# A change to a kernel

A Trainium2 kernel in raw Bass. Each change is traced through the code before it is run; then its result is given, and at the end why.

## The inputs

The reference program's inputs, by name, type and shape:

~~~text
x: float32 [1250, 1024]
src: int32 [21250]
dst: int32 [21250]
edge_weight: float32 [21250]
L0_gnn_bias: float32 [1024]
L1_gnn_rms_w: float32 [1024]
L1_gnn_W_down: float32 [1024, 256]
L1_gnn_Wl: float32 [256, 256]
L1_gnn_Wr: float32 [256, 256]
L1_gnn_att: float32 [4, 64]
L1_gnn_W_up: float32 [256, 1024]
L2_gnn_W: float32 [1024, 1024]
L2_gnn_b: float32 [1024]
L3_gnn_W_self0: float32 [1024, 1024]
L3_gnn_W_neigh0: float32 [1024, 1024]
L3_gnn_b0: float32 [1024]
L3_gnn_W_self1: float32 [1024, 1024]
L3_gnn_W_neigh1: float32 [1024, 1024]
L3_gnn_b1: float32 [1024]
~~~

## The kernel

This version passes the check below. Parts that the changes do not touch are left out, as marked.

~~~python
from contextlib import ExitStack
import concourse.bass as bass
from concourse import mybir
DT = mybir.dt
F32, F32R, I32 = DT.float32, DT.float32r, DT.int32
ALU = mybir.AluOpType
ACT = mybir.ActivationFunctionType
AX = mybir.AxisListType
P = 128
NODES, EDGES = 1250, 21250
FEAT, HID, HEADS = 1024, 256, 4
HEAD_DIM = HID // HEADS
# ... lines 13 to 19 left out
SUB = 55
SUBS = -(-NODES // SUB)
# ... lines 22 to 39 left out
KH = HID // P
QUADS = SUB_TILES // QUAD
# ... lines 42 to 48 left out
class Memory:
# ... lines 50 to 55 left out
    def sem(self, name):
        self.named.append(self.ctx.enter_context(self.nc.semaphore(f"{self.stage}_{name}")))
        return self.named[-1]
    def sems(self, name, n=2):
        return [self.sem(f"{name}{i}") for i in range(n)]
# ... lines 61 to 63 left out
    def clear(self):
        numbers = sorted(sem.num for sem in self.named)
        ends = [n for n in numbers if n + 1 not in numbers]
        if self.gathered:
            low = min(sem.num for sem in self.gathered)
# ... lines 69 to 72 left out
def setup(nc, io, g, edge_fields):
    with ExitStack() as ctx:
# ... lines 75 to 100 left out
        ranges_loaded, att_loaded, made, ident_step = (
            m.sem(n) for n in "ranges_loaded att_loaded made ident_step".split())
        found_ready, found_turned, most_ready, most_turned = (
            m.sem(n) for n in "found_ready found_turned most_ready most_turned".split())
        one_ready, row_made, fields_landed = m.sem("one_ready"), m.sem("row_made"), m.sem("fields_landed")
# ... lines 106 to 113 left out
        def _(pool):
            pool.iota(iota_i[:, :], pattern=[[1, ROWS]], base=0, channel_multiplier=0).then_inc(made, 1)
            pool.iota(row_i[:, :], pattern=[[0, 1]], base=0, channel_multiplier=1).then_inc(made, 1)
            pool.iota(node_i[:, :], pattern=[[SUB, SUBS]], base=0, channel_multiplier=1).then_inc(made, 1)
# ... lines 118 to 127 left out
        def _(act):
            act.wait_ge(one_ready, 1)
            for part in range(2):
                nc.scalar.activation(g["counts_t"][:, part * BLOCKS // 2:(part + 1) * BLOCKS // 2, :],
                                     g["one"][:, :].unsqueeze(2).to_broadcast([P, BLOCKS // 2, ROWS]), ACT.Copy,
# ... lines 133 to 136 left out
        def _(dve):
# ... lines 138 to 151 left out
            nc.vector.tensor_copy(sub_nodes[:, 0, :],
                                  iota_i[:, 0:SUB * SUBS].rearrange("p (b n) -> p b n", n=SUB)[:, :, 0])
            dve.drain()
            nc.vector.tensor_scalar(cell_nodes[:, 1, :], cell_nodes[:, 0, :], float(CELL - 1), None, ALU.add)
            nc.vector.tensor_scalar(sub_nodes[:, 1, :], sub_nodes[:, 0, :], float(SUB - 1), None, ALU.add)
            nc.vector.tensor_scalar(starts[:, 1, :], starts[:, 0, :], float(GROUP), None, ALU.add)
            nc.vector.tensor_scalar(fine_starts[:, 1, :], fine_starts[:, 0, :], float(FINE), None, ALU.add)
            nc.vector.tensor_scalar(g["cell_base"][:, :], row[:, :], float(CELL), None, ALU.mult)
            dve.drain()
            nc.vector.tensor_scalar(starts[:, 0, :], starts[:, 0, :], -1.0, FAR_EDGE, ALU.mult, ALU.add)
            nc.vector.tensor_scalar(fine_starts[:, 0, :], fine_starts[:, 0, :], -1.0, FAR_EDGE, ALU.mult, ALU.add)
# ... lines 163 to 167 left out
            def find(nodes, hit, spans, starts, count, groups):
                wide = [P, count, groups]
                nc.vector.tensor_tensor(hit[:, 0], nodes[:, 1, :].unsqueeze(2).to_broadcast(wide),
                                        spans[:, 0, :].unsqueeze(1).to_broadcast(wide), ALU.is_ge)
                nc.vector.tensor_tensor(hit[:, 1], nodes[:, 0, :].unsqueeze(2).to_broadcast(wide),
                                        spans[:, 1, :].unsqueeze(1).to_broadcast(wide), ALU.is_le)
                dve.drain()
                nc.vector.tensor_tensor(hit[:, 0], hit[:, 0], hit[:, 1], ALU.mult)
                dve.drain()
                nc.vector.tensor_tensor(hit[:, 1], hit[:, 0], starts[:, 1, :].unsqueeze(1).to_broadcast(wide),
                                        ALU.mult)
                nc.vector.tensor_tensor(hit[:, 0], hit[:, 0], starts[:, 0, :].unsqueeze(1).to_broadcast(wide),
                                        ALU.mult)
# ... lines 181 to 192 left out
            nc.vector.tensor_scalar(cell_first[:, :], most[0][:, :], -1.0, FAR_EDGE, ALU.mult, ALU.add)
# ... lines 194 to 196 left out
            nc.vector.tensor_scalar(g["cell_row"][:, :], cell_first[:, :], 1.0 / GROUP, None, ALU.mult)\
# ... lines 198 to 206 left out
            nc.vector.tensor_scalar(lower[:, :], row[:, :], float(PART), -float(PART), ALU.is_ge, ALU.mult)
            nc.vector.tensor_scalar(g["part_sign"][:, 0:1], row[:, :], float(PART), -1.0, ALU.is_lt, ALU.mult)
            nc.vector.tensor_scalar(g["part_sign"][:, 1:2], row[:, :], float(PART), -1.0, ALU.is_ge, ALU.mult)
            nc.vector.tensor_scalar(g["pick"][:, :, :],
                                    g["iota"][:, 0:QUADS * HEADS].unsqueeze(2).to_broadcast([P, QUADS * HEADS, PART]),
                                    row[:, :], None, ALU.is_equal)
            dve.drain()
            nc.vector.tensor_scalar(g["node"][:, :], g["node"][:, :], lower[:, :], 1.0, ALU.add, ALU.add)
            nc.vector.tensor_scalar(held_row[:, 0:1], row[:, :], lower[:, :], None, ALU.add)
            dve.drain()
            nc.vector.tensor_scalar(held_row[:, 1:2], held_row[:, 0:1], float(SUB), None, ALU.is_lt)
            dve.drain()
            nc.vector.tensor_scalar(g["node"][:, :], g["node"][:, :], held_row[:, 1:2], -1.0, ALU.mult, ALU.add)
            dve.drain()
            nc.vector.tensor_scalar(g["far_node"][:, :], g["node"][:, :], -BIG_ROOT, None, ALU.mult)
            dve.wait_ge(att_loaded, 16)
            for h in range(HEADS):
                k, r = h // 2, h % 2 * PART
                nc.vector.tensor_copy(g["att_rows"][r:r + PART, k, HEADS + h:HEADS + h + 1], att[r:r + PART, k:k + 1])
            dve.wait_ge(most_turned, 2)
            nc.vector.tensor_scalar(edge_limits[:, 0:SUBS], most_t[0][:, 0:SUBS], -1.0, FAR_EDGE, ALU.mult,
                                    ALU.add)
# ... lines 229 to 240 left out
            for n, window in enumerate((CELL_VIEW, WINDOW)):
                nc.vector.tensor_scalar(rounds[:, n:n + 1], rounds[:, n:n + 1], 1.0 / window, 0.5 - 0.5 / window,
                                        ALU.mult, ALU.add)
# ... lines 244 to 261 left out
def clear_weights(nc, g, part):
    span = slice(part * WEIGHT_BATCHES // 2, (part + 1) * WEIGHT_BATCHES // 2)
    return nc.scalar.activation(g["weights_held"][0:CELL_COLS, span, :],
                                g["one"][0:CELL_COLS, :].unsqueeze(2)
                                .to_broadcast([CELL_COLS, WEIGHT_BATCHES // 2, BATCH * P]), ACT.Copy, scale=0.0)
def load_table(nc, g, function):
    nc.scalar.activation(g["table_loaded"][:, :], g["one"][:, :], function)
def build_graph(nc, g, edge_fields, wt_d, w_hi, w_lo, xt_first, xt_d):
# ... lines 270 to 274 left out
    with nc.Fori(0, rounds), ExitStack() as ctx:
# ... lines 276 to 290 left out
        next_landed, row_moved = m.sem("next_landed"), m.sem("row_moved")
        m.gathered = [next_landed]
        key_made, part_made, fields_turned, weight_turned, weight_kept = (
            m.sem(n) for n in "key_made part_made fields_turned weight_turned weight_kept".split())
        src_ready, key_ready, weighted_ready, counted, cells_done, added, weight_out = (
            m.sem(n) for n in "src_ready key_ready weighted_ready counted cells_done added weight_out".split())
        degrees_summed, rooted, weight_stored, counts_stored = (
            m.sem(n) for n in "degrees_summed rooted weight_stored counts_stored".split())
        raw_ready = m.sems("raw_ready", KB)
        first_ready = m.sem("first_ready")
        block = m.block(gpsimd_works=True)
        @block.gpsimd
        def _(pool):
            nc.gpsimd.tensor_scalar(g["cell_row"][:, :], g["cell_row"][:, :], CELL_VIEW // GROUP, None, ALU.add)\
# ... lines 305 to 336 left out
        def _(dve):
            nc.vector.memset(ones[:, :].bitcast(F32), 1.0)
            nc.vector.tensor_scalar(src_high[:, :], fields[:, :, 1], 7, None, ALU.logical_shift_right)
            nc.vector.tensor_scalar(key, fields[:, :, 0], g["cell_base"][0:CELLS, :], float(BLOCKS),
                                    ALU.subtract, ALU.mult)
            dve.drain()
            nc.vector.tensor_scalar(fields[:, :, 1], fields[:, :, 1], P - 1, None, ALU.bitwise_and)
            nc.vector.tensor_tensor(key, key, src_high[:, :], ALU.add).then_inc(key_made, 1)
# ... lines 345 to 352 left out
            def make_hot(b):
                s, tiles = b % 2, slice(b * BATCH, (b + 1) * BATCH)
                for hot, held, width, ready in ((src_hot[s], edge_src, P, src_ready),
# ... lines 356 to 362 left out
                    nc.vector.tensor_tensor(
                        hot[:, :, :], g["iota"][:, 0:width].unsqueeze(1).to_broadcast(wide),
                        held[:, tiles, :].rearrange("p g t -> p (g t)").unsqueeze(2).to_broadcast(wide),
                        ALU.is_equal).then_inc(ready, 1)
            def add_counts(b):
# ... lines 368 to 370 left out
                nc.vector.tensor_tensor(held, count_ps[b % 2][:, :].rearrange("p (n a) -> p a n", a=BLOCKS),
                                        held.bitcast(F32), ALU.add).then_inc(added, 1)
            def add_weights(b):
                held = g["weights_held"][0:CELL_COLS, b, :]
                dve.wait_ge(cells_done, b + 1)
                nc.vector.tensor_tensor(held, weight_ps[b % 2][:, :], held, ALU.add).then_inc(weight_out, 1)
# ... lines 377 to 388 left out
            nc.vector.tensor_scalar(g["inverse"][:, :], g["degree"][:, :], 1.0, None, ALU.max)
            dve.drain()
            nc.vector.reciprocal(g["inverse"][:, :], g["inverse"][:, :])
            dve.wait_ge(rooted, 2)
            nc.vector.reciprocal(g["root"][:, :], g["root"][:, :])
# ... lines 394 to 484 left out
class WeightSplit:
    def __init__(self, m, name, dram, width, blocks=KB, scale=None):
# ... lines 487 to 492 left out
        self.raw_free = m.sem(f"{name}_raw_free")
        self.hi_ready = m.sem(f"{name}_hi_ready")
# ... lines 495 to 506 left out
    def low(self, dve, nc):
        for k in range(self.blocks):
            dve.wait_ge(self.hi_ready, k + 1)
            scale = 1.0 if self.scale is None else self.scale[:, k:k + 1]
            nc.vector.scalar_tensor_tensor(out=self.lo[:, k, :], in0=self.raw[:, k % self.slots, :], scalar=scale,
                                           in1=self.hi[:, k, :].bitcast(F32), op0=ALU.mult,
# ... lines 513 to 515 left out
def product(nc, out, hi, lo, split, width=FEAT):
    step = min(width, HALF)
    for k in range(split.blocks):
        split.wait(nc.tensor, k)
        for t, (x, w) in enumerate(((hi, split.hi), (hi, split.lo), (lo, split.hi))):
            for a in range(0, width, step):
                last = nc.tensor.matmul(out[:, a:a + step], x[:, k, :], w[:, k, a:a + step],
                                        start=(k == 0 and t == 0),
                                        stop=(k == split.blocks - 1 and t == 2))
    return last
class Norm:
    def __init__(self, m):
# ... lines 528 to 530 left out
        self.var_ready, self.std_ready = m.sem("ln_var_ready"), m.sem("ln_std_ready")
# ... lines 532 to 535 left out
    def program(self, dve, nc, out, x, n):
# ... lines 537 to 541 left out
        nc.vector.reciprocal(self.rstd[:, :], self.rstd[:, :])
        dve.drain()
        return nc.vector.tensor_scalar(out, x, self.mean_var[:, 0:1], self.rstd[:, :], ALU.subtract,
                                       ALU.mult)
def front_stage(nc, g, io, w_hi, w_lo, xt_first, x1_d, xl_d, xr_d, loop_d, best, summed, first_src, dst_wide):
    EARLY, CLEAR, LAST_FILL = BLOCKS - 3, 4, 48
    LAST_ROW, OWN_ROWS = (BLOCKS - 1) * P, 56
    with ExitStack() as ctx:
# ... lines 550 to 569 left out
        loop_score = m.sb("loop_score", [P, 2, HEADS])
# ... lines 571 to 582 left out
        s = {n: m.sem(n) for n in names.split()}
# ... lines 584 to 586 left out
        def own_messages(engine, first, end, heads):
            for h in heads:
                own_xl = bass.AP(xl_d.tensor, first * SUB * HID + h * HEAD_DIM,
                                 [[HID, OWN_ROWS], [SUB * HID, end - first], [1, HEAD_DIM]])
                engine.dma_start(summed[0:OWN_ROWS, first:end, h, 0:HEAD_DIM], own_xl).then_inc(g["own_loaded"], 16)
        def own_scores(engine, first, end, nodes=PART):
            for t in range(2):
                scores = bass.AP(loop_d.tensor, first * SUB * HEADS + t * KH,
                                 [[HEADS, nodes], [SUB * HEADS, end - first], [1, KH]])
                engine.dma_start(best[t * PART:t * PART + nodes, first:end, :], scores)\
                    .then_inc(g["own_loaded"], 16)
        def last_scores(engine, t):
            for j in range(LAST_ROW // SUB, SUBS):
                first = max(j * SUB, LAST_ROW)
                end = min(j * SUB + PART, first + 16 * ((ROWS - first) // 16))
                engine.dma_start(best[t * PART + first - j * SUB:t * PART + end - j * SUB, j, :],
# ... lines 603 to 611 left out
        def _(sp):
# ... lines 613 to 653 left out
            for tile in range(BLOCKS):
# ... lines 655 to 657 left out
                if tile == EARLY + 2:
# ... lines 659 to 661 left out
                    own_messages(sp, 0, EARLY * P // SUB, range(HEADS))
                    own_scores(sp, 0, EARLY * P // SUB)
# ... lines 664 to 669 left out
            own_messages(sp, EARLY * P // SUB, SUBS, range(HEADS // 2))
            scores_stored(sp, BLOCKS - 1)
            sp.wait_ge(xr_stored[(BLOCKS - 1) % 2], 48 * (BLOCKS // 2) - 16)
            sp.wait_ge(s["last_scored"], 2 * 16 * (SUBS - LAST_ROW // SUB))
# ... lines 674 to 677 left out
        def _(pe):
            def multiply(tile, half):
                u = tile % 2
                passes = [(part, k) for part in range(3) for k in range(KB)]
                for n in range(half * len(passes) // 2, (half + 1) * len(passes) // 2):
# ... lines 683 to 694 left out
                if half == 1:
# ... lines 696 to 737 left out
        def _(act):
# ... lines 739 to 779 left out
            for tile in range(BLOCKS + 2):
# ... lines 781 to 785 left out
                if tile == 0:
                    act.wait_ge(s["rms_ready"], 16)
                    for split in (w, left, right):
                        split.high(act, nc)
# ... lines 790 to 798 left out
            own_scores(act, EARLY * P // SUB, LAST_ROW // SUB)
            own_scores(act, LAST_ROW // SUB, LAST_ROW // SUB + 1, LAST_ROW % SUB)
# ... lines 801 to 803 left out
            own_messages(act, EARLY * P // SUB, SUBS, range(HEADS // 2, HEADS))
        @block.vector
        def _(dve):
# ... lines 807 to 813 left out
            def add_bias(tile):
                u = tile % 2
                dve.wait_ge(x_ready[u], 16 * (tile // 2 + 1))
                nc.vector.tensor_tensor(x[:, u, :], x[:, u, :], bias[:, :], ALU.add).then_inc(s["bias_added"], 1)
            def finish(tile):
# ... lines 819 to 825 left out
                nc.vector.tensor_tensor(y[:, u, :], y_ps[:, :], x[:, u, :], ALU.add).then_inc(s["y_ps_free"], 1)
                dve.drain()
                norm.program(dve, nc, y[:, u, :], y[:, u, :], tile + 1).then_inc(s["normed"], 1)
            def scale_down(tile):
                u = tile % 2
                dve.wait_ge(s["squared"], tile + 1)
                nc.vector.reciprocal(rms[:, u, 1:2], rms[:, u, 1:2])
# ... lines 833 to 836 left out
                nc.vector.tensor_scalar(down[:, :], down_ps[:, :], rms[:, u, 1:2], None, ALU.mult)\
# ... lines 838 to 848 left out
            def take_heads(tile):
# ... lines 850 to 854 left out
                nc.vector.tensor_tensor(loop_sum[:, :], xr_ps[:, :], xl[:, u, :], ALU.add)\
                    .then_inc(s["xr_ready"], 1)
                dve.drain()
                nc.vector.scalar_tensor_tensor(out=loop_sum[:, :], in0=loop_sum[:, :], scalar=SLOPE,
                                               in1=loop_sum[:, :], op0=ALU.mult, op1=ALU.max)
                dve.drain()
                nc.vector.tensor_tensor(loop_sum[:, :], loop_sum[:, :], att_row[:, :], ALU.mult)
                dve.drain()
                nc.vector.tensor_reduce(loop_score[:, u, :].rearrange("p (t k) -> p k t", t=2),
                                        loop_sum[:, :].rearrange("p (k t d) -> p k t d", k=KH, t=2),
                                        AX.X, ALU.add).then_inc(s["xr_whole"], 1)
# ... lines 866 to 868 left out
                                        ALU.subtract).then_inc(s["w_lo_ready"], 1)
            split_x(1)
            dve.wait_ge(s["bias_ready"], 16)
            add_bias(0)
            for tile in range(BLOCKS + 2):
                if tile < BLOCKS:
                    finish(tile)
                if tile == BLOCKS - 1:
                    scale_down(tile - 1)
                if tile >= 2:
                    take_heads(tile - 2)
                if 1 <= tile <= BLOCKS and tile != BLOCKS - 1:
                    scale_down(tile - 1)
                if tile == 0:
                    for split in (w, left, right):
                        split.low(dve, nc)
                    dve.wait_ge(s["att_ready"], 16)
                    add_bias(1)
                    take_turned(0)
                if tile + 2 < BLOCKS:
                    split_x(tile + 2)
                    add_bias(tile + 2)
                if 1 <= tile <= BLOCKS:
                    take_down(tile - 1)
                if 1 <= tile < BLOCKS:
                    take_turned(tile)
                if tile == CLEAR:
                    nc.vector.memset(best[:, :, :], 0.0)
                    nc.vector.memset(summed[:, :, :, :], 1.0).then_inc(s["best_clear"], 1)
def attention_stage(nc, g, src_d, dst_d, xl_d, xr_d, best, summed, x1_d, mixed_d, fetched, first_src, dst_wide):
    UNITS = QUADS * KH
    LAST = SUBS * UNITS
    FIRST_FILL, LAST_FILL = 32, 24
    RAWS = len(fetched.raw)
    FETCH_VISITS, SPLIT_VISITS = (4, 4, 5, 5, 6, 9, 12, 15, 18, 21), (5, 6, 8, 9, 11, 12, 14, 15, 17, 18)
    STORE_LAG, AHEAD_VISIT, AHEAD_NEEDS = 5, 17, -(-len(fetched.mixed) * P // SUB)
    rounds = nc.values_load(g["rounds"][0:1, 1:2], min_val=1, max_val=ROUNDS)
    with nc.Fori(0, rounds) as again, ExitStack() as ctx:
        m = Memory(nc, ctx, "attention")
        def slots(name, shape, dtype=F32, n=2):
            return [m.sb(f"{name}{s}", shape, dtype) for s in range(n)]
        src = [first_src] + slots("src", [P, SUB_TILES], I32)
        dst = slots("dst", [P, SUB_TILES], I32, 4)
        wide = [dst_wide, m.sb("dst_wide1", [P, WINDOW], I32)]
        xr = slots("xr", [P, HID], F32R, 3)
        got = slots("got", [P, SUB_TILES, HID], F32, 3)
        hot_t = slots("hot_t", [P, WINDOW], F32R, 3)
        scaled = slots("scaled", [P, HALF])
        bent = slots("bent", [P, HALF], F32, 3)
        far = slots("far", [P, WINDOW], F32, 3)
        score_rows = m.sb("score_rows", [P, HALF], F32R)
        apart = slots("apart", [P, HALF], F32, QUADS)
        unit_max = slots("unit_max", [P, QUADS, KH])
        new_best = slots("new_best", [P, KH], F32R)
        fall = slots("fall", [P, KH])
        shift = slots("shift", [P, P + 2 * HEADS], F32R)
        shifted_rows = m.sb("shifted_rows", [P, HALF])
        clamped = m.sb("clamped", [P, QUAD, QUADS * HEADS])
        keep = slots("keep", [SUB, HEADS])
        hot = slots("hot", [P, SUB_TILES + 1, SUB])
        weighted = slots("weighted", [P, SUB_TILES, HEADS, HEAD_DIM + 1])
        inverse = m.sb("inverse", [SUB, HEADS])
        mixed = slots("mixed", [SUB, HID])
        nothing = m.sb("nothing", [ROWS - SUB * SUBS, HEAD_DIM])
        message_ps = [m.ps(f"message_ps{s}", [P, HALF]) for s in range(2)]
        spread_ps = [m.ps(f"spread_ps{s}", [P, HALF]) for s in range(2)]
        row_ps = [m.ps(f"row_ps{s}", [P, HALF]) for s in range(2)]
        mix_ps = [m.ps(f"mix_ps{s}", [P, HALF]) for s in range(2)]
        cleared, nothing_made, nothing_stored = (m.sem(n) for n in "cleared nothing_made nothing_stored".split())
        src_ready, dst_ready, xr_ready, raw_ready = (
            m.sems(f"{n}_ready", k) for n, k in (("src", 3), ("dst", 4), ("xr", 3), ("raw", RAWS)))
        w_high_ready, w_low_ready, next_loaded, ahead_loaded = (
            m.sem(n) for n in "w_high_ready w_low_ready next_loaded ahead_loaded".split())
        wide_ready = m.sems("wide_ready")
        got_ready = [m.sems(f"got_ready{s}_", QUADS) for s in range(3)]
        m.gathered = [sem for slot in got_ready for sem in slot]
        hot_t_ready, message_ready, scaled_ready, bent_ready, scored, rows_ready, far_ready, spread_out, maxed = (
            m.sem(n) for n in
            "hot_t_ready message_ready scaled_ready bent_ready scored rows_ready far_ready spread_out maxed".split())
        fall_ready, shift_ready, shifted, shifted_out, turned, clamp_ready, exp_ready, keep_ready, hot_ready = (
# ... lines 949 to 954 stand in the diff
            return u % QUADS, u // QUADS
        def pair_of(u):
            a, k = half_of(u)
            return 2 * (a * KH + k), 2 * (a * KH + k) + 2
        @block.sync
        def _(sp):
            def load(j):
                base = sp.value_load(g["edge_first"][0:1, j:j + 1], min_val=0, max_val=P * ROW_EDGES - FINE)
                edge = sp.snap(base + again * WINDOW, min_val=0, max_val=EDGES_HELD - WINDOW)
                window = bass.ds(edge, WINDOW)
                if j >= 3:
                    sp.wait_ge(got_ready[j % 3][QUADS - 1], 16 * QUAD * (j // 3))
                if j >= 1:
                    sp.dma_start(src[j % 3][:, :], src_d[window].rearrange("(p t) -> p t", p=P))\
                        .then_inc(src_ready[j % 3], 16)
                if j >= 2:
                    sp.wait_ge(far_ready, j - 1)
                if j >= 1:
                    sp.dma_start(wide[j % 2][:, :], dst_d[window].partition_broadcast(P)).then_inc(wide_ready[j % 2], 16)
                if j >= 4:
                    sp.wait_ge(hot_ready, j - 3)
                sp.dma_start(dst[j % 4][:, :], dst_d[window].rearrange("(p t) -> p t", p=P))\
                    .then_inc(dst_ready[j % 4], 16)
                if j >= 3:
                    sp.wait_ge(shifted, j - 2)
                else:
                    sp.wait_ge(cleared, j + 1)
                held = min(PART, 32 * ((ROWS - j * SUB) // 32))
                for part in range(2):
                    sp.dma_start(xr[j % 3][part * PART:part * PART + held, :].bitcast(F32),
                                 xr_d[part][j * SUB:j * SUB + held, :]).then_inc(xr_ready[j % 3], 16)
            def fetch(k):
                if k >= RAWS:
                    sp.wait_ge(w_low_ready, 2 * (k - RAWS + 1))
                sp.dma_start(fetched.raw[k % RAWS][:, :], fetched.rows[k]).then_inc(raw_ready[k % RAWS], 16)
            def load_next():
                base = sp.value_load(g["edge_first"][0:1, 0:1], min_val=0, max_val=P * ROW_EDGES - FINE)
                edge = sp.snap(base + again * WINDOW + WINDOW, min_val=0, max_val=EDGES_HELD - WINDOW)
                window = bass.ds(edge, WINDOW)
                last = SUBS - 1 - (SUBS - 1) % 3
                sp.wait_ge(got_ready[0][QUADS - 1], 16 * QUAD * (last // 3 + 1))
                sp.dma_start(src[0][:, :], src_d[window].rearrange("(p t) -> p t", p=P)).then_inc(next_loaded, 16)
                sp.wait_ge(far_ready, SUBS)
                sp.dma_start(wide[0][:, :], dst_d[window].partition_broadcast(P)).then_inc(next_loaded, 16)
            def load_ahead():
                for t, tile in enumerate(fetched.x):
                    sp.dma_start(tile[:, :], rows(x1_d, t)).then_inc(ahead_loaded, 16)
                for b in range(2):
                    sp.wait_ge(mixed_stored[b], 16 * ((AHEAD_NEEDS + 1 - b) // 2))
                for t, tile in enumerate(fetched.mixed):
                    sp.dma_start(tile[:, :], rows(mixed_d, t)).then_inc(ahead_loaded, 16)
            def store(j):
                sp.wait_ge(out_ready, j + 1)
                sp.dma_start(mixed_d[j * SUB:(j + 1) * SUB, :], mixed[j % 2][:, :])\
                    .then_inc(mixed_stored[j % 2], 16)
            load(0)
            load(1)
            load(2)
            sp.wait_ge(nothing_made, 1)
            for h in range(HEADS):
                sp.dma_start(mixed_d[SUB * SUBS:ROWS, h * HEAD_DIM:(h + 1) * HEAD_DIM], nothing[:, :])\
                    .then_inc(nothing_stored, 16)
            for j in range(3, SUBS):
                load(j)
                if j >= STORE_LAG:
                    store(j - STORE_LAG)
                for k, visit in enumerate(FETCH_VISITS):
                    if j == visit:
                        fetch(k)
                if j == AHEAD_VISIT:
                    load_ahead()
            load_next()
            for j in range(SUBS - STORE_LAG, SUBS):
                store(j)
            sp.wait_ge(next_loaded, 32)
            sp.wait_ge(nothing_stored, 16 * HEADS)
            sp.wait_ge(ahead_loaded, 16 * (len(fetched.x) + len(fetched.mixed)))
            for r in range(RAWS):
                sp.wait_ge(raw_ready[r], 16 * (len(fetched.rows) // RAWS))
            for s in range(2):
# ... lines 1035 to 1048 left out
        def _(pe):
            def messages(i):
                j, a, k, b = i // UNITS, i % UNITS // KH, i % KH, i % 2
# ... lines 1052 to 1054 left out
                if i % UNITS == 0:
# ... lines 1056 to 1068 left out
            def score(i):
                j, a, k = i // UNITS, i % UNITS // KH, i % KH
                pe.wait_ge(bent_ready, i + 1)
                nc.tensor.matmul(row_ps[j % 2][:, :], g["att_rows"][:, k, (1 - a) * HEADS:(1 - a) * HEADS + P],
                                 bent[i % 3][:, :], start=(i % UNITS == 0), stop=(i % UNITS == UNITS - 1),
                                 skip_group_check=True).then_inc(scored, 1)
            def spread(j, u):
                i = j * UNITS + u
                if u == 0:
                    pe.wait_ge(rows_ready, j + 1)
                elif i >= 2:
                    pe.wait_ge(maxed, i - 1)
                nc.tensor.matmul(spread_ps[u % 2][:, :], picked(g, *pair_of(u)), score_rows[:, :],
                                 start=True, stop=True).then_inc(spread_out, 1)
            def take_shift(j):
                pe.wait_ge(shift_ready, j + 1)
                for a in range(QUADS):
                    last = nc.tensor.matmul(row_ps[j % 2][:, :], shift[j % 2][:, (1 - a) * HEADS:(1 - a) * HEADS + P],
# ... lines 1087 to 1096 left out
            def mix(j, tiles):
                for t in tiles:
                    if t % QUAD == 0:
                        pe.wait_ge(weighed, QUADS * j + t // QUAD + 1)
                    last = nc.tensor.matmul(mix_ps[j % 2][0:2 * SUB, 0:HEADS * (HEAD_DIM + 1)],
# ... lines 1102 to 1104 left out
                    if t == SUB_TILES - 1:
                        last.then_inc(mixed_in, 1)
# ... lines 1107 to 1110 left out
            for i in range(LAST + 2 * UNITS):
                j, q = i // UNITS, i % UNITS
# ... lines 1113 to 1133 left out
                if q == 3 and j >= 2:
                    mix(j - 2, range(7, SUB_TILES))
                if j < 2:
                    fill(8)
            pe.wait_ge(bent_ready, LAST)
            for _ in range(LAST_FILL):
                nc.tensor.matmul(message_ps[0][:, 0:PAIR], picked(g, 0, 2), picked(g, 0, 4), start=True, stop=True)
        @block.scalar
        def _(act):
            load_table(nc, g, ACT.Exp)
            def mark_far(j):
                if j >= 1:
                    act.wait_ge(wide_ready[j % 2], 16 * ((j + 1) // 2))
                nc.scalar.activation(far[j % 3][:, :].rearrange("p (t e) -> p t e", e=P),
                                     wide[j % 2][:, :].rearrange("p (e t) -> p t e", e=P), ACT.Square,
                                     bias=g["far_node"][:, j:j + 1], scale=BIG_ROOT).then_inc(far_ready, 1)
            def find_nodes(j):
                act.wait_ge(far_ready, j + 1)
                nc.scalar.activation(hot_t[j % 3][:, :], far[j % 3][:, :], ACT.Relu, bias=g["one"][:, :],
                                     scale=-1.0 / BIG_ROOT ** 2).then_inc(hot_t_ready, 1)
            def scale(i):
                act.wait_ge(message_ready, i + 1)
                nc.scalar.activation(scaled[i % 2][:, :], message_ps[i % 2][:, :], ACT.Copy, scale=SLOPE)\
                    .then_inc(scaled_ready, 1)
            def take_rows(j):
                act.wait_ge(scored, (j + 1) * UNITS)
                nc.scalar.activation(score_rows[:, :], row_ps[j % 2][:, :], ACT.Copy).then_inc(rows_ready, 1)
            def keep_sums(j):
                b = j % 2
                held = keep[b][:, :].rearrange("p (k t) -> p t k", t=2)
                for part in range(2):
                    last = nc.scalar.activation(held[:, part, :], fall[b][part * PART:part * PART + SUB, :], ACT.Exp)
                last.then_inc(keep_ready, 1)
            def take_shifted(j):
                act.wait_ge(shifted, j + 1)
                nc.scalar.activation(shifted_rows[:, :], row_ps[j % 2][:, :], ACT.Copy).then_inc(shifted_out, 1)
            def exponentials(j):
                act.wait_ge(clamp_ready, j + 1)
                nc.scalar.activation(
                    weighted[j % 2][:, :, :, HEAD_DIM].rearrange("p (a t) h -> p t a h", t=QUAD),
                    clamped[:, :, :].rearrange("p t (a h) -> p t a h", a=QUADS), ACT.Exp).then_inc(exp_ready, 1)
            def high(n):
                k, columns = n // 2, slice(n % 2 * HALF, (n % 2 + 1) * HALF)
                act.wait_ge(raw_ready[k % RAWS], 16 * (k // RAWS + 1))
                nc.scalar.activation(fetched.hi[k][:, columns], fetched.raw[k % RAWS][:, columns], ACT.Copy)\
                    .then_inc(w_high_ready, 1)
            mark_far(0)
            find_nodes(0)
            for i in range(LAST + 2 * UNITS):
                j, q = i // UNITS, i % UNITS
                if q == 0 and 2 <= j <= SUBS + 1:
                    exponentials(j - 2)
                if i < LAST:
                    scale(i)
                if q == 0 and 2 <= j <= SUBS + 1:
                    keep_sums(j - 2)
                if q == 0 and j in SPLIT_VISITS:
                    high(SPLIT_VISITS.index(j))
                if q == 1 and 1 <= j <= SUBS:
                    take_rows(j - 1)
                if q == (0 if j == 0 else 2) and j + 1 < SUBS:
                    mark_far(j + 1)
                if q == (0 if j == 0 else 3) and j + 1 < SUBS:
                    find_nodes(j + 1)
                if q == 3 and 1 <= j <= SUBS:
                    take_shifted(j - 1)
        @block.vector
        def _(dve):
            def clear(s):
                nc.vector.memset(xr[s][:, :].bitcast(F32), 0.0).then_inc(cleared, 1)
            def bend(i):
                dve.wait_ge(scaled_ready, i + 1)
                nc.vector.tensor_tensor(bent[i % 3][:, :], message_ps[i % 2][:, :], scaled[i % 2][:, :], ALU.max)\
                    .then_inc(bent_ready, 1)
            def take_max(j, u):
                a, k = half_of(u)
                held = far[j % 3][:, a * HALF:(a + 1) * HALF]
                dve.wait_ge(spread_out, j * UNITS + u + 1)
                nc.vector.tensor_tensor_reduce(apart[a][:, :] if k == 0 else held, spread_ps[u % 2][:, :], held,
                                               1.0, best[:, j, k:k + 1], ALU.subtract, ALU.max, unit_max[j % 2][:, a, k:k + 1])\
# ... lines 1214 to 1222 stand in the diff
                                        g["part_sign"][:, :].unsqueeze(1).to_broadcast([P, KH, 2]), ALU.mult)\
                    .then_inc(shift_ready, 1)
                nc.vector.tensor_tensor(fall[b][:, :], best[:, j, :], now, ALU.subtract).then_inc(fall_ready, 1)
            def keep_best(j):
                dve.wait_ge(fall_ready, j + 1)
                nc.vector.tensor_copy(best[:, j, :], new_best[j % 2][:, :].bitcast(F32))
            def find_edges(j):
                dve.wait_ge(dst_ready[j % 4], 16 * (j // 4 + 1))
                shape = [P, SUB_TILES, SUB]
                nc.vector.tensor_tensor(hot[j % 2][:, 0:SUB_TILES, :], g["iota"][:, j * SUB:(j + 1) * SUB].unsqueeze(1)
                                        .to_broadcast(shape), dst[j % 4][:, :].unsqueeze(2).to_broadcast(shape),
                                        ALU.is_equal).then_inc(hot_ready, 1)
            def clamp(j):
                dve.wait_ge(turned, j + 1)
                nc.vector.tensor_scalar(clamped[:, :, :], row_ps[j % 2][:, :].rearrange("p (t r) -> p t r", r=P)
# ... lines 1238 to 1245 stand in the diff
                                        .to_broadcast([P, QUAD * HEADS, HEAD_DIM]), ALU.mult)\
                    .then_inc(weighed, 1)
# ... lines 1248 to 1265 stand in the diff
                                        inverse[:, :].unsqueeze(2).to_broadcast([SUB, HEADS, HEAD_DIM]), ALU.mult)\
                    .then_inc(out_ready, 1)
            def low(n):
                k, columns = n // 2, slice(n % 2 * HALF, (n % 2 + 1) * HALF)
                dve.wait_ge(w_high_ready, n + 1)
                nc.vector.tensor_tensor(fetched.lo[k][:, columns], fetched.raw[k % RAWS][:, columns],
                                        fetched.hi[k][:, columns].bitcast(F32), ALU.subtract).then_inc(w_low_ready, 1)
            for s in range(3):
                clear(s)
            for s in range(2):
                nc.vector.memset(hot[s][:, SUB_TILES, :], 0.0)
                nc.vector.memset(shift[s][:, :].bitcast(F32), 0.0)
            dve.drain()
            nc.vector.memset(nothing[:, :], 0.0).then_inc(nothing_made, 1)
            dve.wait_ge(g["own_loaded"], 16 * (2 * HEADS + 3 * 2))
            for i in range(LAST + 3 * UNITS):
                j, q = i // UNITS, i % UNITS
                if q == 0 and 2 <= j <= SUBS + 1:
                    clamp(j - 2)
                    weigh(j - 2, 0)
                    weigh(j - 2, 1)
                if q == 2 and 1 <= j <= SUBS:
                    take_max(j - 1, 0)
                    take_max(j - 1, 1)
                if q == 3 and 1 <= j <= SUBS:
                    take_max(j - 1, 3)
                    take_best(j - 1)
                if i < LAST:
                    bend(i)
                if q == 2 and 1 <= j <= SUBS:
                    take_max(j - 1, 2)
                if q == 3 and 1 <= j <= SUBS:
                    find_edges(j - 1)
                    keep_best(j - 1)
                if q == 3 and j in SPLIT_VISITS:
                    low(SPLIT_VISITS.index(j))
                if q == 3 and 3 <= j <= SUBS + 2:
                    finish(j - 3)
class Fetched:
    def __init__(self, m, io):
        self.w_hi = [m.sb(f"w_hi{k}", [P, FEAT], F32R, side="right") for k in range(3)]
        self.w_lo = [m.sb(f"w_lo{k}", [P, FEAT], F32R, side="right") for k in range(3)]
        self.up_hi = [m.sb(f"up_hi{k}", [P, FEAT], F32R, side="right") for k in range(KH)]
        self.up_lo = [m.sb(f"up_lo{k}", [P, FEAT], F32R, side="right") for k in range(KH)]
        self.raw = [m.sb(f"raw{r}", [P, FEAT], side="right") for r in range(KB - 3)]
        self.x = [m.sb(f"x{t}", [P, FEAT], side="right") for t in range(2)]
        self.mixed = [m.sb(f"mixed{t}", [P, HID], side="right") for t in range(4)]
        self.rows = [rows(io["L1_gnn_W_up"], k) for k in range(KH)] + [rows(io["L2_gnn_W"], k) for k in range(KB)]
        self.hi = [t[:, :] for t in self.up_hi + self.w_hi]
        self.lo = [t[:, :] for t in self.up_lo + self.w_lo]
GCN, GCN_SUM, SELF, NEIGH, HIDDEN_SUM, SELF_NEXT, NEIGH_NEXT, LAST_SUM = range(8)
def layers_stage(nc, g, io, mixed_d, x1_d, x2_d, x3_d, self_d, hidden_d, out_d, fetched):
    DENSE, SUMS, TURNED = (GCN, SELF, NEIGH, SELF_NEXT, NEIGH_NEXT), (GCN_SUM, HIDDEN_SUM, LAST_SUM), (SELF, SELF_NEXT)
    PHASES, LAST = 8, BLOCKS - 1
    MIXED_SLOTS, UP_SLOTS, UP_AHEAD, MIXED_AHEAD = len(fetched.mixed), 3, 2, 3
    SPLIT, RAWS = len(fetched.w_hi), len(fetched.raw)
    WEIGHTS = {SELF: io["L3_gnn_W_self0"], NEIGH: io["L3_gnn_W_neigh0"], SELF_NEXT: io["L3_gnn_W_self1"],
               NEIGH_NEXT: io["L3_gnn_W_neigh1"]}
    STORED = {GCN: x2_d, GCN_SUM: x3_d, SELF: self_d, HIDDEN_SUM: hidden_d, SELF_NEXT: self_d, LAST_SUM: out_d}
    NORMED = (GCN, GCN_SUM, LAST_SUM)
    BIASES = {GCN_SUM: io["L2_gnn_b"], SELF: io["L3_gnn_b0"], SELF_NEXT: io["L3_gnn_b1"]}
    EVEN, ODD = range(0, BLOCKS, 2), range(1, BLOCKS, 2)
    SIDE_LOADS = ([(GCN_SUM, 0), (SELF, 0)] + [(HIDDEN_SUM, t) for t in EVEN] + [(SELF_NEXT, 0)]
                  + [(LAST_SUM, t) for t in EVEN])
    REST_LOADS = ([(GCN_SUM, t) for t in range(BLOCKS)] + [(HIDDEN_SUM, t) for t in ODD]
                  + [(SELF_NEXT, t) for t in range(BLOCKS)] + [(LAST_SUM, t) for t in ODD])
    def unit(phase, t):
        return phase * BLOCKS + t
    def output(phase, t):
        return list(STORED).index(phase) * BLOCKS + t
    def turn_number(phase, t):
        return (0 if phase == GCN else 1 + TURNED.index(phase)) * BLOCKS + t
    def sum_number(phase, t):
        return SUMS.index(phase) * BLOCKS + t
    def raw_number(phase, k):
        return KB - SPLIT + list(WEIGHTS).index(phase) * KB + k if phase in WEIGHTS else k - SPLIT
    with ExitStack() as ctx:
        m = Memory(nc, ctx, "layers")
        parts_hi = m.sb("parts_hi", [P, BLOCKS - KH, FEAT], F32R)
        parts_lo = m.sb("parts_lo", [P, BLOCKS - KH, FEAT], F32R)
# ... lines 1346 to 1365 left out
        side_ready, side_free, rest_ready, rest_free, loop_added, half_summed, half_normed = (
            m.sem(n) for n in "side_ready side_free rest_ready rest_free loop_added half_summed half_normed".split())
        w_high_ready, w_low_ready, w_free, parts_free = (
            m.sem(n) for n in "w_high_ready w_low_ready w_free parts_free".split())
        mixed_turned, mixed_high, mixed_low, up_multiplied, up_free = (
            m.sem(n) for n in "mixed_turned mixed_high mixed_low up_multiplied up_free".split())
        turned, turned_high, turned_low, multiplied, dense_high, y_ps_free, y_ready = (
            m.sem(n) for n in "turned turned_high turned_low multiplied dense_high y_ps_free y_ready".split())
# ... lines 1374 to 1689 left out
        def _(dve):
# ... lines 1691 to 1703 left out
            def take_dense(phase, t):
# ... lines 1705 to 1707 left out
                nc.vector.scalar_tensor_tensor(out=lo[t], in0=y_ps[n % 2][:, :], scalar=scale, in1=hi[t].bitcast(F32),
                                               op0=ALU.mult, op1=ALU.subtract).then_inc(y_ps_free, 1)
            def add_loops(t):
                dve.wait_ge(counts_ready[t % 2], 16 * (t // 2 + 1))
                nc.vector.tensor_tensor(counts[t % 2][:, t, :], counts[t % 2][:, t, :].bitcast(F32), g["ident"][:, :],
                                        ALU.add).then_inc(loop_added, 1)
# ... lines 1714 to 1722 left out
            def finish_up(t):
# ... lines 1724 to 1727 left out
                nc.vector.tensor_tensor(out, up_ps[:, :], up_tile(t), ALU.add).then_inc(up_free, 1)
                dve.drain()
                normalise(GCN, t, out)
            def finish_gcn(t):
# ... lines 1732 to 1736 left out
                nc.vector.scalar_tensor_tensor(out=out, in0=y_ps[n % 2][:, :], scalar=g["root"][:, t:t + 1],
                                               in1=side[:, :], op0=ALU.mult, op1=ALU.add).then_inc(y_ps_free, 1)
# ... lines 1739 to 1741 left out
                nc.vector.scalar_tensor_tensor(out=out, in0=out, scalar=0.0, in1=rest[:, :], op0=ALU.max,
                                               op1=ALU.add).then_inc(rest_free, 1)
                dve.drain()
                normalise(GCN_SUM, t, out)
            def finish_self(phase, t):
# ... lines 1747 to 1750 left out
                nc.vector.tensor_tensor(out, y_ps[n % 2][:, :], side[:, :], ALU.add).then_inc(y_ps_free, 1)
# ... lines 1752 to 1754 left out
                if phase == SELF_NEXT:
                    dve.wait_ge(rest_ready, 16 * (REST_LOADS.index((phase, t)) + 1))
                    nc.vector.tensor_tensor(out, out, rest[:, :], ALU.add).then_inc(rest_free, 1)
                    dve.drain()
                dve.sem_inc(y_ready, 1)
            def finish_sum(phase, t):
# ... lines 1761 to 1769 left out
                nc.vector.scalar_tensor_tensor(out=out, in0=y_ps[n % 2][:, :], scalar=g["inverse"][:, t:t + 1],
                                               in1=own[:, :], op0=ALU.mult, op1=ALU.add).then_inc(y_ps_free, 1)
# ... lines 1772 to 1777 left out
            def finish_last():
# ... lines 1779 to 1781 left out
                for h in range(2):
                    columns = slice(h * HALF, (h + 1) * HALF)
                    dve.wait_ge(half_summed, h + 1)
                    nc.vector.scalar_tensor_tensor(out=out[:, columns], in0=y_ps[n % 2][:, columns],
                                                   scalar=g["inverse"][:, LAST:LAST + 1], in1=rest[:, columns],
                                                   op0=ALU.mult, op1=ALU.add)
# ... lines 1788 to 1792 left out
                nc.vector.reciprocal(norm.rstd[:, :], norm.rstd[:, :])
                dve.drain()
                for h in range(2):
                    columns = slice(h * HALF, (h + 1) * HALF)
                    nc.vector.tensor_scalar(out[:, columns], out[:, columns], norm.mean_var[:, 0:1], norm.rstd[:, :],
                                            ALU.subtract, ALU.mult).then_inc(half_normed, 1)
# ... lines 1799 to 1842 left out
def graph_layers(nc, io, out):
# ... lines 1844 to 1849 left out
    loop_d = dram("loop_d", [ROWS, HEADS])
    wt_d = dram("wt_d", [WEIGHT_BATCHES * BATCH * CELL, ROWS])
    with ExitStack() as ctx:
        m = Memory(nc, ctx, "all")
        g = {
# ... lines 1855 to 1862 left out
            "inverse": m.sb("inverse", [P, BLOCKS]),
            "counts_d": dram("counts_d", [ROWS, BLOCKS * P]),
            "own_loaded": m.sem("own_loaded"),
        }
        with ExitStack() as edges:
            m = Memory(nc, edges, "edges")
            g |= {
# ... lines 1870 to 1872 left out
                "pick": m.sb("pick", [P, QUADS * HEADS, PART], F32R),
                "att_rows": m.sb("att_rows", [P, KH, P + 2 * HEADS]),
# ... lines 1875 to 1880 left out
            with ExitStack() as inner:
# ... lines 1882 to 1895 left out
                summed = m.sb("summed", [PART, SUBS, HEADS, HEAD_DIM + 1])
# ... lines 1897 to 1940 left out
~~~

## The check

Each version is built for the chip and then run in the instruction-level simulator with its race detector on. The run must end, and the outputs must be finite and agree with the reference within bounds. A version can fail by a data race, a semaphore race, a deadlock, NaN or inf, wrong values, a read of memory that it has not written, or a refusal by the build. The simulator fills memory that was never written with NaN and refuses most reads of bytes that still belong to an earlier tile.

## Change 1, to the kernel above

~~~diff
--- before.py
+++ after.py
@@ -949,6 +949,8 @@
             m.sem(n) for n in
             "fall_ready shift_ready shifted shifted_out turned clamp_ready exp_ready keep_ready hot_ready".split())
         weighed, mixed_in, out_ready = (m.sem(n) for n in "weighed mixed_in out_ready".split())
+        best_found, lowered, summed_up, guarded, inverted = (
+            m.sem(n) for n in "best_found lowered summed_up guarded inverted".split())
         mixed_stored = m.sems("mixed_stored")
         block = m.block(gpsimd_works=True)
         def half_of(u):
@@ -1214,9 +1216,10 @@
                     .then_inc(maxed, 1)
             def take_best(j):
                 b = j % 2
-                dve.drain()
-                nc.vector.tensor_tensor(new_best[b][:, :], unit_max[b][:, 0, :], unit_max[b][:, 1, :], ALU.max)
-                dve.drain()
+                dve.wait_ge(maxed, (j + 1) * UNITS)
+                nc.vector.tensor_tensor(new_best[b][:, :], unit_max[b][:, 0, :], unit_max[b][:, 1, :], ALU.max)\
+                    .then_inc(best_found, 1)
+                dve.wait_ge(best_found, j + 1)
                 now = new_best[b][:, :].bitcast(F32)
                 nc.vector.tensor_tensor(shift[b][:, HEADS:2 * HEADS].rearrange("p (k t) -> p k t", t=2),
                                         now.unsqueeze(2).to_broadcast([P, KH, 2]),
@@ -1238,8 +1241,8 @@
                                         [:, :, 0:QUADS * HEADS], BOUND, None, ALU.min).then_inc(clamp_ready, 1)
             def weigh(j, half):
                 b, tiles = j % 2, slice(half * QUAD, (half + 1) * QUAD)
-                dve.wait_ge(exp_ready, j + 1)
-                dve.wait_ge(hot_ready, j + 1)
+                if half == 0:
+                    dve.wait_ge(exp_ready, j + 1)
                 nc.vector.tensor_tensor(weighted[b][:, tiles, :, 0:HEAD_DIM].rearrange("p t h d -> p (t h) d"),
                                         got[j % 3][:, tiles, :].rearrange("p t (h d) -> p (t h) d", h=HEADS),
                                         weighted[b][:, tiles, :, HEAD_DIM:].rearrange("p t h d -> p (t h) d")
@@ -1248,18 +1251,17 @@
             def finish(j):
                 b = j % 2
                 whole = summed[0:SUB, j]
-                dve.wait_ge(keep_ready, j + 1)
+                dve.wait_ge(mixed_in, j + 1)
                 nc.vector.tensor_tensor(whole, whole, keep[b][:, :].unsqueeze(2)
-                                        .to_broadcast([SUB, HEADS, HEAD_DIM + 1]), ALU.mult)
-                dve.drain()
-                dve.wait_ge(mixed_in, j + 1)
+                                        .to_broadcast([SUB, HEADS, HEAD_DIM + 1]), ALU.mult).then_inc(lowered, 1)
+                dve.wait_ge(lowered, j + 1)
                 nc.vector.tensor_tensor(whole, mix_ps[b][0:SUB, 0:HEADS * (HEAD_DIM + 1)]
-                                        .rearrange("p (h d) -> p h d", h=HEADS), whole, ALU.add)
-                dve.drain()
-                nc.vector.tensor_scalar(inverse[:, :], whole[:, :, HEAD_DIM], 1e-16, None, ALU.add)
-                dve.drain()
-                nc.vector.reciprocal(inverse[:, :], inverse[:, :])
-                dve.drain()
+                                        .rearrange("p (h d) -> p h d", h=HEADS), whole, ALU.add).then_inc(summed_up, 1)
+                dve.wait_ge(summed_up, j + 1)
+                nc.vector.tensor_scalar(inverse[:, :], whole[:, :, HEAD_DIM], 1e-16, None, ALU.add).then_inc(guarded, 1)
+                dve.wait_ge(guarded, j + 1)
+                nc.vector.reciprocal(inverse[:, :], inverse[:, :]).then_inc(inverted, 1)
+                dve.wait_ge(inverted, j + 1)
                 if j >= 2:
                     dve.wait_ge(mixed_stored[b], 16 * (j // 2))
                 nc.vector.tensor_tensor(mixed[b][:, :].rearrange("p (h d) -> p h d", h=HEADS), whole[:, :, 0:HEAD_DIM],
~~~

### Trace

1. Hunks in order.
   - Five semaphores are added: best_found, lowered, summed_up, guarded, inverted.
   - take_best: the first drain becomes a wait on maxed, and the second becomes an increment and wait on best_found. Buffers are unit_max and new_best.
   - weigh: the exp_ready wait is kept only for half 0, and the hot_ready wait goes. Buffers are weighted, got and (for PE) hot.
   - finish: the keep_ready wait goes and mixed_in moves in front of the multiply. Four drains become waits on lowered, summed_up, guarded and inverted. Buffers are keep[b], summed, mix_ps[b], inverse and mixed[b].

2. Sizes. SUBS = ceil(1250/55) = 23. take_best reads unit_max[b][:, 0] and [:, 1], and take_max runs for u = 0..3, so QUADS = 2, KH = 2 and UNITS = 4. LAST = 92.

3. take_best. Is maxed at (j+1)*4 reachable and sufficient? For j = 0, visit 1 runs take_max(0,0) and (0,1) at q = 2, then take_max(0,2) after bend, then take_max(0,3) at q = 3 just before take_best(0). That is four increments against a wait for 4. For j = 10 the value is 44, and for j = 22 it is 92. take_max(j+1, ...) comes only in the next visit, so the count is exact. All four unit_max writes are then complete.

4. new_best. The max increments best_found to j+1, `dve.wait_ge(best_found, j + 1)` follows, and then the shift multiply and the fall subtract read `now`. Both readers stand after the wait. The vector page of the Trainium skill says that a semaphore removes the stale same-engine read, and this supplies one. best[:, j] was read by all four take_max instructions before this, and keep_best still waits on fall_ready before it copies.

5. finish chain. The multiply writes `whole` and increments lowered. The add waits lowered >= j+1, reads `whole` and increments summed_up. The tensor_scalar waits summed_up, writes inverse and increments guarded. The reciprocal waits guarded and increments inverted. The last multiply waits inverted. Each happens once per j, so the values are 1 at j = 0, 11 at j = 10 and 23 at j = 22. No wait precedes its own increment. inverse is rewritten by finish(j+1) only after a whole visit of other DVE instructions, with the mixed product issued ahead of it. That write-after-read is ordered by finish(j+1)'s own waits on lowered and summed_up, whose increments stand after finish(j)'s mixed product on the same engine.

6. mix_ps[b] is read by the add after mixed_in >= j+1, as before. The multiply touches only SBUF, so moving the wait earlier harms nothing by itself. Could it cause a cycle? PE's mix(j) ends at visit j+2, q = 3, and finish(j) stands at visit j+3, q = 3. DVE waited there anyway, so no new cycle appears.

7. weigh, half 1. The half-0 call stands immediately before it on the same queue and has waited exp_ready >= j+1. Exponentials for both halves come from one ACT instruction, so half 1 is covered.

8. weigh without hot_ready. PE's mix reads hot[j%2] on the strength of weighed. find_edges(j) is issued by DVE at visit j+1, q = 3, and weigh(j,0) at visit j+2, q = 0, later on the same queue. weigh itself does not read hot. Does weighed cover the earlier write? The vector queue is strict FIFO, and the next operation does not start until the pipe empties. The kernel also relies on this where `memset(best)` is covered by best_clear on the following `memset(summed)`. In addition, clamp(j) and the exp_ready wait lie between. The hot read is ordered.

9. weigh's overwrite of weighted[b]: finish(j-2), at visit j+1, waited mixed_in >= j-1, before weigh(j). That closes the reuse.

10. finish without keep_ready. keep[b] is written by ACT in keep_sums(j), with `last.then_inc(keep_ready, 1)`. Does mixed_in >= j+1 imply that this write is done? ACT's order at visit j+2, q = 0 is exponentials(j), scale(i), keep_sums(j). mixed_in comes from PE's mix(j), which waits weighed, which follows exp_ready. exp_ready is carried by exponentials(j), which stands before keep_sums(j). That path alone does not cover keep_sums.

11. Is there another path in a middle trip, j = 10, visit 12? ACT issues scale(48), keep_sums(10), scale(49), scale(50), scale(51). DVE's bend(49) waits scaled_ready >= 50, and scale(49) stands behind keep_sums(10). DVE reaches finish(10) at visit 13, q = 3, after bend(55), so it has waited on ACT instructions later than keep_sums(10). ACT is strict FIFO, so keep[0] is covered through DVE's own waits. The same holds for j = 0.

12. The tail has no scale or bend from i = 92 on. For j = 21, keep_sums(21) is at visit 23, q = 0. ACT then runs take_rows(22) at q = 1, which increments rows_ready. PE's spread(22, 0) waits rows_ready >= 23, and DVE's take_max(22, 0) waits for that spread. DVE's finish(21), at visit 24, lies after it. Covered.

13. For j = 22, visit 24, ACT runs exponentials(22) and then keep_sums(22). Does anything later on ACT give a signal? scale needs i < 92. high needs j in SPLIT_VISITS, whose last entry is 18. take_rows and take_shifted need j <= 23. mark_far and find_nodes are long past. The loop ends at i = 99. keep_sums(22) is therefore ACT's last work, and its only increment is keep_ready.

14. DVE after that: clamp(22), weigh(22,0) waiting exp_ready >= 23, weigh(22,1), finish(21) at visit 24, q = 3, then finish(22) at visit 25, q = 3. finish(22) waits only mixed_in >= 23. The chain is exponentials(22), weigh, mix(22), mixed_in, and none of it passes through keep_sums(22). The multiply then reads keep[0] while ACT's two writes of keep[0] are ordered by nothing. The printed lines leave no waiter on keep_ready. PE's loop body is partly left out, but its mix shows a wait on weighed only.

15. In time, keep_sums(22) is two tiny activations, while two weigh products and the matmuls lie in between, so the values would most likely be right. If read early, keep[0] would hold keep_sums(20)'s finite numbers. The defect is missing order, not certain wrong data.

16. The five extra semaphores count against the 256 on the core, of which some are reserved. The total cannot be formed from the printed lines. The names stand after the got_ready group, so that group is not split.

17. Weighing. The drain replacements, weighed and maxed all close. The lost wait on keep_ready is covered for j = 0..21 and open for j = 22, on every schedule as far as ordering goes. A race detector should report ACT's write of keep[0] against DVE's read in finish(22). The remaining doubt is an unseen wait or the detector's view of the tail. The forecast is a data race.

Verdict before the run: it fails with a data race (chance of passing: 20 in 100).

### Result

The version failed with a data race.

~~~text
RaceCondition: Single-core race (core 0)
READ(attention_keep0) without proper synchronization with prior op WRITE(attention_keep0) which is Activation instruction #572, but this READ is only synchronized with Activation instructions through #571.
Prior Instruction I-7042 : ACT Activation out=[dt.float32@attention_keep0_set:[[4, 55], [2, 2]]] in=[dt.float32@attention_fall0_set:[[2, 55], [1, 2]], 0, 1, 0] func=ActivationFunctionType.Exp 
Current Instruction I-8007 : DVE TensorTensor wait:S[attention_mixed_in]>=23 out=[dt.float32@heads_summed_set+5720:[[5980, 55], [1, 260]]] in=[dt.float32@heads_summed_set+5720:[[5980, 55], [1, 260]], dt.float32@attention_keep0_set:[[4, 55], [1, 4], [0, 65]]] op=AluOpType.mult  update:S[attention_lowered]++1
~~~

## Trying a fix

Steps 13 and 14 found it. The READ, I-8007, is the multiply of `finish(22)`, behind `attention_mixed_in` >= 23. Activation #572, I-7042, is the part 0 write of `keep_sums(22)`; the order reaches only #571. The repair restores the wait on `keep_ready`, whose increment follows both writes.

~~~diff
--- before.py
+++ after.py
@@ -1252,4 +1252,5 @@
                 b = j % 2
                 whole = summed[0:SUB, j]
+                dve.wait_ge(keep_ready, j + 1)
                 dve.wait_ge(mixed_in, j + 1)
                 nc.vector.tensor_tensor(whole, whole, keep[b][:, :].unsqueeze(2)
~~~

`keep_sums` raises `keep_ready` once per j, on its second activation, so the wait for j + 1 covers both writes, up to 23 at j = 22. The count is reachable, since ACT needs nothing from `finish(j)` to issue `keep_sums(j)`, and no space is added. The remaining risk is a fault hidden behind this one, such as the removed `hot_ready` wait, but the same code passed for earlier j before the report. A pass is likely. Chance of passing: 91 in 100.

The patched version passed the check.

The run confirms that the restored wait on `keep_ready` ends the race; it was not run on a chip. It is a cure: the last increment follows both writes of `keep_sums(22)`. The patch gives up the change's removal of this wait in `finish`. For j up to 21 the wait adds no order that later ACT signals had not given; a wait at j = 22 alone would give the missing order too. The removed `hot_ready` wait was not tested alone.

## Why change 1 failed

The rule is in the Trainium skill's architecture page: engines run in parallel and only semaphores order them, so a chip has the same hazard. Before the change, `dve.wait_ge(keep_ready, j + 1)` stood ahead of the multiply and protected `keep[b]` on every trip. Two short activations against two products and the matmuls make a stale read unlikely on a chip; not run.

The trace in hindsight. The forecast was right, by the real cause. Steps 13 and 14 decided it by walking ACT's last visit and finding nothing after `keep_sums(22)` that signals, except `keep_ready` itself.

Step 5 says "only after a whole visit of other DVE instructions". That fails for j = 21 to 22: visit 25 holds no DVE work but `finish(22)`. What lies between is its own multiply and add with the `lowered` and `summed_up` waits.

Step 8 says "the next operation does not start until the pipe empties". The vector page adds that a next op that is not held starts earlier and that the DRAIN is no visibility fence.

The patched version also leaves out the `hot_ready` wait and has the same drain replacements, so the check accepts those together; the chip is not run. The doubt in step 17 about an unseen wait is settled: none covered `keep[0]`.

To carry over. When a cross-engine wait is removed because later work on the producer engine implies it, walk the last trips of the loop, where that later work has ended, and find a signal carried by the producer's final write, or by work ordered after it, that the reader waits for directly or through another engine.
